# A change to a kernel

A Trainium2 kernel in raw Bass. Each change is traced through the code before it is run; then its result is given, and at the end why.

## The inputs

From the reference program:

~~~python
kernel_name = 'mk_decoder_preln_d4_seqx_r8_71f38a'
~~~

The reference program's inputs, by name, type and shape:

~~~text
x: float32 [32, 64, 128]
ctx_1024: float32 [32, 64, 128]
fside_BxS2_0: float32 [32, 64]
mask_BxS2_ff1: float32 [32, 64]
L0_attn_W: float32 [128, 384]
L0_attn_b: float32 [384]
L0_xattn_ig_kernel: float32 [384, 4]
L0_xattn_ig_bias: float32 [4]
L0_xattn_fg_kernel: float32 [384, 4]
L0_xattn_fg_bias: float32 [4]
L0_xattn_outnorm_weight: float32 [4, 32]
L0_ffn_clip_x: float32 [1]
L0_ffn_clip_down: float32 [1]
L0_ffn_w_gate: float32 [352, 128]
L0_ffn_w_up: float32 [352, 128]
L0_ffn_w_down: float32 [128, 352]
L1_attn_Wq: float32 [128, 128]
L1_attn_bq: float32 [128]
L1_attn_Wk: float32 [128, 128]
L1_attn_bk: float32 [128]
L1_attn_Wv: float32 [128, 128]
L1_attn_bv: float32 [128]
L1_attn_Wo: float32 [128, 128]
L1_attn_bo: float32 [128]
L1_attn_gamma: float32 [16]
L1_xattn_Wq: float32 [128, 128]
L1_xattn_Wk: float32 [128, 32]
L1_xattn_Wv: float32 [128, 32]
L1_xattn_Wo: float32 [128, 128]
L1_xattn_time_bias_weight: float32 []
L1_ffn_ln1_w: float32 [128]
L1_ffn_ln1_b: float32 [128]
L1_ffn_ln2_w: float32 [128]
L1_ffn_ln2_b: float32 [128]
L1_ffn_conv_w: float32 [128, 1, 3]
L1_ffn_attn_w: float32 [128, 384]
L1_ffn_proj_w: float32 [128, 128]
L1_ffn_router_w: float32 [128, 4]
L1_ffn_expert_wv: float32 [4, 128, 1024]
L1_ffn_expert_proj: float32 [4, 512, 128]
L2_attn_W_qkv: float32 [128, 384]
L2_xattn_W: float32 [128, 256]
L2_xattn_b: float32 [128]
L2_ffn_centroids: float32 [8, 128]
L2_ffn_W1: float32 [8, 128, 512]
L2_ffn_b1: float32 [8, 512]
L2_ffn_W2: float32 [8, 512, 128]
L2_ffn_b2: float32 [8, 128]
L3_attn_W_in: float32 [3072, 128]
L3_attn_b_in: float32 [3072]
L3_attn_W_out: float32 [128, 1024]
L3_attn_b_out: float32 [128]
L3_xattn_W_v: float32 [128, 128]
L3_xattn_b_v: float32 [128]
L3_xattn_W_k: float32 [128, 128]
L3_xattn_b_k: float32 [128]
L3_xattn_W_q: float32 [128, 128]
L3_xattn_b_q: float32 [128]
L3_xattn_W_o: float32 [128, 128]
L3_xattn_b_o: float32 [128]
L3_ffn_gate_w: float32 [64, 128]
L3_ffn_gate_b: float32 [64]
L3_ffn_expert_w: float32 [64, 128, 128]
L3_ffn_expert_b: float32 [64, 128]
~~~

## The kernel

This version passes the check below. Parts that the changes do not touch are left out, as marked.

~~~python
from contextlib import ExitStack
from itertools import zip_longest
import numpy as np
import concourse.bass as bass
from concourse import mybir
from concourse.alu_op_type import AluOpType as ALU
ACT = mybir.ActivationFunctionType
F32 = mybir.dt.float32
BF16 = mybir.dt.bfloat16
I32 = mybir.dt.int32
AX = mybir.AxisListType.X
RMAX = bass.bass_isa.ReduceOp.max
NSEQ, SEQ, D = 32, 64, 128
A_GROUPS = 2
HALVES = 2
P = 128
TILES = NSEQ * SEQ // P
TPG = 4
E1, DFF1 = 4, 512
E2, DFF2 = 8, 512
E3 = 64
GROUPS = TILES // TPG
BPG = 2 * TPG
TOK = TPG * P
T2, B2, N2 = TPG // HALVES, BPG // HALVES, TOK // HALVES
# ... lines 26 to 32 left out
QUADS = -(-(NSEQ * SEQ // BLOCK + E3 - 1) // QUAD)
# ... lines 34 to 45 left out
       ("w3q", 1024), ("w3qs", 1024), ("w3k", 1024), ("w3ks", 1024), ("w3v", 1024), ("w3o", 1024),
       ("x3q", 128), ("x3k", 128), ("x3v", 128), ("x3o", 128), ("gate3", 64)]
VECS = [("b0q", 1), ("b0k", 1), ("b1q", 1), ("b1k", 1), ("ln1w", 1), ("ln1b", 1), ("ln2w", 1), ("ln2b", 1),
        ("conv", 3), ("b1g", 32), ("b3q", 8), ("b3qs", 8), ("b3k", 8), ("b3ks", 8), ("b3xq", 1), ("b3xk", 1),
        ("b0v", 128), ("gate0b", 8), ("onw", 128), ("b1v", 64), ("b1o", 128), ("gamma", 16), ("x2bias", 128),
        ("b3v", 512), ("b3o", 128), ("b3xv", 64), ("b3xo", 128), ("gate3b", 64),
        ("clip_x", 1), ("clip_down", 1), ("tbw", 1)]
STEP0 = {"l1x": 0, "l1f": 4, "l3a": 8, "l3x": 12}
D_STEPS, D_SHIFTS = 16, 12
GROUPED = ["l1a", "l1x", "l1f", "l3x"]
SC64 = 64.0 ** -0.5
N_NORMS = {"a": 4, "d": 10}
D_BANKS = (406, 186, 220)
D_OWN = {"a": 122, "act": 24, "dve": 238, "pool": 21}
def offsets(parts):
    at, out = 0, {}
    for name, n in parts:
        out[name] = (at, n)
        at += n
    return out, at
class Signal:
    def __init__(self, sem, per):
        self.sem, self.per, self.made = sem, per, 0
    def at(self, g, k):
        return g * self.per + (k + 1)
class Own:
    def __init__(self, eng, sig, g):
        self.eng, self.sig, self.g, self.last = eng, sig, g, None
    def did(self, ins, sig=None):
        sig = sig or self.sig
        ins.then_inc(sig.sem, 1)
        self.last = (sig, sig.made)
        sig.made += 1
        return ins
    def sync(self):
        sig, k = self.last
        self.eng.wait_ge(sig.sem, sig.at(self.g, k))
class Work:
    def __init__(self, T, xg, xn, xnT, ctxT, qT, kT, soft, probsT, v_tm, t_a, bigD, oraw, vbd0, stats, mv, rstd, veps, mlw,
                 small, peak):
        self.T = T
        self.xg, self.xn, self.xnT, self.ctxT, self.qT, self.kT = xg, xn, xnT, ctxT, qT, kT
        self.soft, self.probsT, self.v_tm, self.t_a = soft, probsT, v_tm, t_a
        self.bigD, self.oraw, self.vbd0, self.mlw = bigD, oraw, vbd0, mlw
        self.stats, self.mv, self.rstd, self.veps, self.small, self.peak = stats, mv, rstd, veps, small, peak
# ... lines 91 to 96 stand in the diff
        self.next, self.claims = 0, [None] * BANKS
        self.fill_no, self.read_no, self.slot, self.reader = {}, {}, {}, {}
        self.counts = {"act": 0, "dve": 0}
    def claim(self, pe, g, key, reader):
        while self.claims[self.next] is not None and self.claims[self.next] not in self.read_no:
            self.next = (self.next + 1) % BANKS
        before = self.claims[self.next]
        if before is not None:
            self.wait_read(pe, g, before)
        self.claims[self.next] = key
        self.slot[key] = self.next
        self.next = (self.next + 1) % BANKS
        self.reader[key] = reader
        return self.psum[:, self.slot[key], :]
# ... lines 111 to 117 left out
    def wait_read(self, eng, g, key):
        reader, k = self.read_no[key]
        eng.wait_ge(self.read[reader].sem, self.read[reader].at(g, k))
    def take(self, eng, g, key):
        eng.wait_ge(self.filled.sem, self.filled.at(g, self.fill_no[key]))
        return self.psum[:, self.slot[key], :]
    def done(self, own, key, ins):
        reader, k = self.read_no[key]
        sig = self.read[reader]
        assert sig.made == k, (key, sig.made, k)
        own.did(ins, sig)
def build(nc, io, out, stop=99):
# ... lines 130 to 133 left out
    with ExitStack() as ctx:
# ... lines 135 to 137 left out
        def sig(name, per):
            name = "_".join(str(n) for n in name) if isinstance(name, tuple) else name
            if name not in sems:
                sems[name] = Signal(ctx.enter_context(nc.semaphore(name)), per)
            assert sems[name].per == per, name
            return sems[name]
# ... lines 144 to 175 left out
        w2a_e = region_b[:, 0:4096].rearrange("p (e f) -> p e f", e=E2)
        w2b_e = region_b[:, 4096:8192].rearrange("p (e c o) -> p e c o", e=E2, c=4)
        qk3 = region_b[:, 0:4096].rearrange("p (k c t) -> p k c t", k=2, c=4)
        vbd3 = region_b[:, 4096:8192].rearrange("p (b c e d) -> p b c e d", b=BPG, c=4, e=2)
# ... lines 180 to 185 left out
        t_a = sb("t_a", [P, 3, TOK])
        t_b = sb("t_b", [P, 3, TOK])
        soft = sb("soft", [P, 4, TOK])
# ... lines 189 to 196 left out
        hpad = sb("hpad", [P, BPG, SEQ + 2])
        tbias = sb("tbias", [P, TILES, SEQ])
# ... lines 199 to 204 left out
        b2sb = sb("b2sb", [E2, D])
# ... lines 206 to 213 left out
        mx = sb("mx", [P, 4, 8])
# ... lines 215 to 224 left out
        bigD = t_b[:, 0:2, :].rearrange("p a t -> p (a t)").rearrange("p (j n) -> p j n", j=TPG)
        ranks = t_b[:, 0:2, :].rearrange("p a (t e) -> p (a t) e", e=E3)
        chosen = soft[:, 0:2, :].rearrange("p a (t e) -> p (a t) e", e=E3)
# ... lines 228 to 240 left out
        W0 = Work(TPG, xg=xg[:, :, :], xn=xn[:, :, :], xnT=xnT[:, :], ctxT=ctxT[:, :], qT=qT[:, :], kT=kT[:, :],
                  soft=soft[:, :, :], probsT=probsT[:, :, :], v_tm=v_tm, t_a=t_a[:, :, :], bigD=bigD, oraw=oraw,
                  vbd0=vbd0, stats=stats[:, :, :], mv=mv[:, :, :], rstd=rstd[:, :], veps=veps[:, :], mlw=mlw, small=small, peak=gm[:, 1:2])
        at = {"a": 2048, "b": BPG * 132, "c": 2048 + TPG * 132}
# ... lines 245 to 252 left out
        W1 = Work(TPG, xg=y_g, xn=in_tiles(room("a", 512)), soft=in_rows(room("a", 2048)), probsT=in_rows(room("a", 2048)),
                  t_a=in_rows(room("a", 1536)), xnT=room("b", TOK), ctxT=room("b", TOK), qT=room("b", TOK), kT=room("b", TOK),
# ... lines 255 to 260 left out
        def half(i):
            T, B, N = slice(T2 * i, T2 * i + T2), slice(B2 * i, B2 * i + B2), slice(N2 * i, N2 * i + N2)
            def tiles(ap):
                return ap.rearrange("p (j e) -> p j e", j=T2)
            W = Work(T2, xg=xg[:, T, :], xn=xn[:, T, :], xnT=xnT[:, N], ctxT=ctxT[:, N], qT=qT[:, N], kT=kT[:, N],
                     soft=soft[:, T, :], probsT=probsT[:, T, :], v_tm=tiles(mT[:, 0, N]), t_a=t_a[:, :, N], bigD=None, oraw=None,
                     vbd0=None, stats=stats[:, T, :], mv=mv[:, T, :], rstd=rstd[:, T], veps=veps[:, T], mlw=None,
                     small=small_of[i], peak=None)
            W.y_g, W.oT, W.t_b, W.mT, W.vbd, W.hpad = y_g[:, T, :], oT[:, N], t_b[:, :, N], mT[:, :, N], vbd[:, B], hpad[:, B, :]
            W.mx, W.rs, W.g4 = mx[:, T, :], rs[:, i, :], g4[:, T, :]
            W.g4b, W.g4c, W.onehot = tiles(qT[:, N2 * i:N2 * i + 128]), tiles(qT[:, N2 * i + 128:N2 * i + 256]), tiles(oT[:, N2 * i:N2 * i + 128])
            W.grouped4 = [t_b[:, 0, N], t_b[:, 1, N], t_b[:, 2, N], qT[:, N]]
            W.gT, W.o_tm = kT[0:E2, N], tiles(t_a[:, 2, N])
            W.acts, W.o3, W.oT3, W.qk3, W.vbd3 = acts[:, :, :, N], o3[:, T, :], oT3[:, :, N], qk3[:, :, :, N], vbd3[:, B]
            return W
        HALF = [half(i) for i in range(HALVES)]
# ... lines 277 to 281 left out
        def bc(ap, shape):
            return ap.to_broadcast(shape)
        S_, A_, B_, C_, D_ = (banks("setup", 9, 0, 9), banks("a", 27 * A_GROUPS, 17 * A_GROUPS, 10 * A_GROUPS), banks("b", 9, 5, 4),
                              banks("c", 1, 0, 1), banks("d", *D_BANKS))
# ... lines 286 to 290 left out
        def settle(eng):
            eng.nop(nofuse=True)
        def step3(W, odd):
            return W.soft[:, :, :].rearrange("p t (q e k) -> p t q e k", q=4, e=2)[:, :, :, odd, :]
# ... lines 295 to 297 left out
        def _(pe):
# ... lines 299 to 306 left out
            def seq(ap, b):
                return ap[:, SEQ * b:SEQ * b + SEQ]
# ... lines 309 to 331 left out
            for i in range(2):
                pe.wait_ge(sig("setup_diag", 2).sem, i + 1)
                full(S_, 0, ("ct_rows", i), C["blockones"], t_a[:, i, :], "dve")
                full(S_, 0, ("mask_rows", i), C["blockones"], t_b[:, i, :], "dve")
            for i, w in enumerate((wg_nat, wu_nat)):
# ... lines 337 to 348 left out
            S_.fill("wds_rows", mm(b[:, 0:P], C["ones"], t_a[:, 2, 0:P]))
            def single_head(B, g, t, wqkv, n_ln, xn_sig, probs, W):
# ... lines 351 to 363 left out
                turn(B, g, (t, "pT"), lambda j: W.soft[:, 0, P * j:P * j + P], T=W.T)
# ... lines 365 to 371 left out
            def program_a(g, s, W):
# ... lines 373 to 375 left out
                yield from single_head(A_, g, t, C["w0_qkv"], 0, XN, sig(("a_probs", s), 1), W)
# ... lines 377 to 405 left out
                def cT(j):
# ... lines 407 to 409 left out
                    for p in range(2):
                        ins = tr(b[:, P * p:P * p + P], W.soft[:, j, P * p:P * p + P])
# ... lines 412 to 424 left out
            with nc.tensor.Fori(0, GROUPS // A_GROUPS) as g:
                take_turns(*(program_a(g, s, WORK[s]) for s in range(A_GROUPS)))
            with nc.tensor.Fori(0, GROUPS) as g:
                def src(j):
                    if j == 0:
                        pe.wait_ge(sig("b_xq", 1).sem, sig("b_xq", 1).at(g, 0))
                    return t_a[:, 1, P * j:P * j + P]
# ... lines 432 to 437 left out
            with nc.tensor.Fori(0, GROUPS) as g:
                b = C_.claim(pe, g, "down", "dve")
# ... lines 440 to 444 left out
                C_.fill("down", ins)
# ... lines 446 to 451 left out
            def mix(g, t, W, i, pT):
# ... lines 453 to 455 left out
                b = psum[:, D_.slot[key], :]
# ... lines 457 to 475 left out
            def softmax_heads(g, t, s, W):
                def scores(i):
                    b = D_.claim(pe, g, (t, "s", i), "dve")
                    wait_grouped(g, (t, "q"), s, i)
                    for tt in range(2):
                        for e in range(2):
                            q = 2 * tt + e
                            ins = mm(b[64 * e:64 * e + 64, 256 * tt:256 * tt + 256], seq(W.grouped4[i], q),
                                     W.mT[:, :, SEQ * q:SEQ * q + SEQ])
                    D_.fill((t, "s", i), ins)
                def probs_turn(i):
                    b = D_.claim(pe, g, (t, "pT", i), "act")
                    EX = sig(("d_exp", s), D_STEPS)
                    pe.wait_ge(EX.sem, EX.at(g, STEP0[t[0]] + i))
                    for p in range(4):
                        ins = tr(b[:, P * p:P * p + P], W.soft[:, i % 2, P * p:P * p + P])
                    D_.fill((t, "pT", i), ins)
                for n in range(6):
                    if n < 4:
                        scores(n)
                    if 1 <= n < 5:
                        probs_turn(n - 1)
                    if n >= 2:
                        i = n - 2
                        D_.wait_read(pe, g, (t, "pT", i))
                        if i == 0:
                            D_.wait_read(pe, g, (t, "v"))
                        mix(g, t, W, i, lambda tt, p, e: W.probsT[:, i % 2, 256 * tt + P * p + 64 * e:256 * tt + P * p + 64 * e + 64])
                    yield
            def program_d(g, s, W):
# ... lines 506 to 571 left out
                def down(e, w):
# ... lines 573 to 630 left out
                D_.wait_read(pe, g, (("l3a", s), "xnT"))
                for hh in range(2):
# ... lines 633 to 649 left out
                    pe.wait_ge(QK.sem, QK.at(g, 8 * hh + 7))
# ... lines 651 to 663 left out
                    for j in range(T2):
                        b = D_.claim(pe, g, (t, "pT", j), "act")
                        EX = sig(("d_exp", s), D_STEPS)
                        pe.wait_ge(EX.sem, EX.at(g, STEP0["l3a"] + 2 * hh + 1))
# ... lines 668 to 741 left out
            with nc.tensor.Fori(0, PASSES) as g:
# ... lines 743 to 748 left out
                def blocks(q):
                    _, columns_of = nc.values_load_multi_w_load_instructions(
# ... lines 751 to 773 left out
        def _(act):
# ... lines 775 to 876 left out
            def softmax_heads(own, g, t, s, W):
                SH, EX = sig(("d_shift", s), D_SHIFTS), sig(("d_exp", s), D_STEPS)
                for n in range(6):
                    if n < 4:
                        p = W.soft[:, n % 2, :]
                        if t[0] == "l3x":
                            D_.wait_read(act, g, (t, "s", n))
                            run(own, p, p, ACT.Exp, EX, scale=SC8)
                        else:
                            act.wait_ge(SH.sem, SH.at(g, STEP0[t[0]] + n))
                            run(own, p, p, ACT.Exp, EX)
                    if 1 <= n < 5:
                        evac(D_, own, g, (t, "pT", n - 1), W.probsT[:, (n - 1) % 2, :])
                    yield
            def program_d(own, g, s, W):
# ... lines 892 to 948 left out
                for e in range(E2):
                    if e >= 2:
                        D_.take(act, g, (t, "down", e - 2))
# ... lines 952 to 954 left out
                    if e == 4:
                        evac(D_, own, g, (t, "gT"), W.gT, N2, rows=slice(0, E2))
                    yield
                yield
                evac(D_, own, g, (("l3a", s), "xnT"), W.xnT, N2)
                yield
                for hh in range(2):
                    t = ("l3a", s, hh)
# ... lines 963 to 965 left out
                    SH, EX = sig(("d_shift", s), D_SHIFTS), sig(("d_exp", s), D_STEPS)
                    for odd in range(2):
                        act.wait_ge(SH.sem, SH.at(g, STEP0["l3a"] + 2 * hh + odd))
                        run(own, step3(W, odd), step3(W, odd), ACT.Exp, EX)
# ... lines 970 to 985 left out
                yield from softmax_heads(own, g, t, s, W)
                evac(D_, own, g, (t, "oT"), W.oT, N2)
            wait_load(act, "sorted_blank")
            with nc.scalar.Fori(0, GROUPS) as g:
                own = Own(act, sig("d_act", D_OWN["act"]), g)
                take_turns(*(program_d(own, g, s, HALF[s]) for s in range(HALVES)))
# ... lines 992 to 1007 left out
        def _(dve):
            V = nc.vector
            def norm_stats(own, g, src, ph, W):
# ... lines 1011 to 1013 left out
                settle(dve)
                for j in range(W.T):
                    own.did(V.bn_aggr(W.mv[:, j, :], W.stats[:, j, :]), sig(ph + "_var", N_NORMS[ph[0]]) if j == W.T - 1 else None)
            def norm_scale(own, g, src, dst, ph, n_rstd, xn_sig, W):
                R = sig(ph + "_rstd", N_NORMS[ph[0]])
                dve.wait_ge(R.sem, R.at(g, n_rstd))
                for j in range(W.T):
                    own.did(V.tensor_scalar(dst[:, j, :], src[:, j, :], W.mv[:, j, 0:1], W.rstd[:, j:j + 1],
                                            ALU.subtract, ALU.mult), xn_sig)
            def first_max(own, W, values, n, hot, made=None):
                shape = [P, W.T, n]
                m = W.small[:, 0, 0:W.T]
                own.did(V.tensor_reduce(m, values, AX, ALU.max))
                own.sync()
                tmp = W.t_a[:, 1, 0:W.T * n].rearrange("p (j e) -> p j e", e=n)
                own.did(V.tensor_tensor(tmp, values, bc(m.unsqueeze(2), shape), ALU.is_equal))
                own.sync()
                own.did(V.tensor_tensor(tmp, tmp, bc(C["desc"][:, 0:n].unsqueeze(1), shape), ALU.mult))
                own.sync()
                m2 = W.small[:, 1, 0:W.T]
                own.did(V.tensor_reduce(m2, tmp, AX, ALU.max))
                own.sync()
                own.did(V.tensor_tensor(hot, tmp, bc(m2.unsqueeze(2), shape), ALU.is_equal), made)
            def heads(ap, h):
                return ap.rearrange("p (h d) -> p h d", h=h)
            def single_head(B, own, g, t, bv, dst, shift, exp, W, probs=None):
                b = B.take(dve, g, (t, "v"))[:, 0:P * W.T]
                v4 = heads(b, W.T)
                if bv is None:
                    B.done(own, (t, "v"), V.tensor_copy(W.v_tm[:, :, :], v4))
                else:
                    B.done(own, (t, "v"), V.tensor_tensor(W.v_tm[:, :, :], v4, bc(bv.unsqueeze(1), [P, W.T, D]), ALU.add))
                b = B.take(dve, g, (t, "s"))[:, 0:P * W.T]
                s4 = heads(W.soft[:, 0, 0:P * W.T], W.T)
                B.done(own, (t, "s"), V.scalar_tensor_tensor(s4, heads(b, W.T), D ** -0.5,
                                                            bc(C["bd_causal"].unsqueeze(1), [P, W.T, P]), ALU.mult, ALU.add))
                own.sync()
                m = W.small[:, 0, 0:W.T]
                own.did(V.tensor_reduce(m, s4, AX, ALU.max))
                own.sync()
                own.did(V.tensor_tensor(s4, s4, bc(m.unsqueeze(2), [P, W.T, P]), ALU.subtract), shift)
                yield
                dve.wait_ge(exp.sem, exp.at(g, 0))
                if probs is not None:
                    own.did(V.tensor_tensor(W.soft[:, 0, :], W.soft[:, 0, :], W.soft[:, 2, :], ALU.subtract))
                    own.sync()
                    own.did(V.scalar_tensor_tensor(W.soft[:, 0, :], W.soft[:, 0, :], 1.0, W.soft[:, 1, :], ALU.add, ALU.mult), probs)
                    own.sync()
                own.did(V.tensor_reduce(W.small[:, 1, 0:W.T], s4, AX, ALU.add))
# ... lines 1063 to 1072 left out
                B.done(own, (t, "o"), ins)
# ... lines 1074 to 1082 left out
            S_.done(own, "ct", V.tensor_copy(small[:, 1, 0:TILES], b[:, 0:TILES]))
            own.sync()
            DG = sig("setup_diag", 2)
            for i in range(2):
                for k, dst in ((1, t_a), (0, t_b)):
                    ins = V.tensor_tensor(heads(dst[:, i, :], 8), bc(C["eye64"].unsqueeze(1), [P, 8, SEQ]),
                                          bc(small[:, k, 8 * i:8 * i + 8].unsqueeze(2), [P, 8, SEQ]), ALU.mult)
                    own.did(ins, DG if k == 0 else None)
            for i in range(2):
                tb = tbias[:, 8 * i:8 * i + 8, :]
                b = S_.take(dve, 0, ("ct_rows", i))
                S_.done(own, ("ct_rows", i), V.tensor_tensor(tb, heads(b, 8), bc(small[:, 1, 8 * i:8 * i + 8].unsqueeze(2), [P, 8, SEQ]), ALU.subtract))
# ... lines 1095 to 1101 left out
                S_.done(own, ("mask_rows", i), V.scalar_tensor_tensor(tb, tb, C["tbw"], heads(b, 8), ALU.mult, ALU.add))
# ... lines 1103 to 1108 left out
            for i, w in enumerate((wg_nat, wu_nat)):
                sc = wsc[0:FF0C, 4 * i:4 * i + 4]
                own.did(V.tensor_reduce(sc, w, AX, ALU.max, apply_absolute_value=True))
# ... lines 1112 to 1116 left out
                own.did(V.tensor_tensor(w, w, bc(small[0:FF0C, 2, 0:4].unsqueeze(2), [FF0C, NCH0, D]), ALU.mult))
# ... lines 1118 to 1120 left out
                own.did(V.tensor_scalar(w, w, MAGIC, None, ALU.subtract), WQ)
            sc = wsc[:, 16:17]
            own.did(V.tensor_reduce(sc, wdn_nat, AX, ALU.max, apply_absolute_value=True))
# ... lines 1124 to 1130 left out
            own.did(V.tensor_scalar(wdn_nat, wdn_nat, MAGIC, None, ALU.subtract), WQ)
            own.did(V.tensor_scalar(t_a[:, 2, 0:P], C["ident"], sc, None, ALU.mult), WQ)
            for i, w in enumerate((wgT, wuT)):
                b = S_.take(dve, 0, ("wT", i))
                S_.done(own, ("wT", i), V.tensor_copy(w[:, :], b[:, 0:FF0]))
            b = S_.take(dve, 0, ("wT", 2))
            S_.done(own, ("wT", 2), V.tensor_copy(wdT[:, :, :], heads(b[0:FF0C, :], NCH0)))
            b = S_.take(dve, 0, "wds_rows")
            S_.done(own, "wds_rows", V.tensor_copy(wdsB[:, :], b[:, 0:P]))
# ... lines 1140 to 1146 left out
            def program_a(own, g, s, W):
# ... lines 1148 to 1155 left out
                yield from single_head(A_, own, g, ("l0a", s), C["b0v"], W.xg, sig(("a_shift", s), 1), sig(("a_exp", s), 1), W,
# ... lines 1157 to 1160 left out
                A_.done(own, (t, "ctx_gates"), V.tensor_tensor(ctx_gates, b[:, 0:32].rearrange("p (j k) -> p j k", j=TPG),
                                                               bc(C["gate0b"].unsqueeze(1), [P, TPG, 8]), ALU.add))
# ... lines 1163 to 1167 left out
                A_.done(own, (t, "gates"), V.tensor_tensor(gates, b[:, 0:32].rearrange("p (j k) -> p j k", j=TPG), ctx_gates, ALU.add))
# ... lines 1169 to 1174 left out
                own.did(V.scalar_tensor_tensor(ml(3), gates[:, :, 4:8], 0.0, ml(2), ALU.min, ALU.subtract), sig(("a_logf", s), 1))
                b = A_.take(dve, g, (t, "cum"))
                A_.done(own, (t, "cum"), V.tensor_copy(W.mlw[:, 4, :], b[:, 0:16]))
                own.sync()
                own.did(V.tensor_tensor(ml(5), gates[:, :, 0:4], ml(4), ALU.subtract))
                own.sync()
                own.did(V.tensor_tensor(W.bigD[:, :, :].rearrange("p j (h t) -> p (j h) t", h=4),
                                        bc(C["eye64"].unsqueeze(1), [P, 16, SEQ]),
                                        bc(W.mlw[:, 5, :].unsqueeze(2), [P, 16, SEQ]), ALU.mult), sig(("a_wdiag", s), 1))
                yield
                def log_decay(j):
                    b = A_.take(dve, g, (t, "w", j))
                    sd = heads(W.soft[:, j, 0:256], 4)
                    A_.done(own, (t, "w", j), V.tensor_tensor(sd, heads(b[:, 0:256], 4), bc(C["causal"].unsqueeze(1), [P, 4, SEQ]), ALU.add))
                    own.sync()
                    own.did(V.tensor_reduce(W.mlw[:, 6, 4 * j:4 * j + 4], sd, AX, ALU.max))
                    own.sync()
                    own.did(V.tensor_tensor(sd, sd, bc(W.mlw[:, 6, 4 * j:4 * j + 4].unsqueeze(2), [P, 4, SEQ]), ALU.subtract),
                            sig(("a_dshift", s), 4))
                def weigh(j):
                    dve.wait_ge(sig(("a_dlog", s), 4).sem, sig(("a_dlog", s), 4).at(g, j))
                    own.did(V.tensor_tensor(W.soft[:, j, 256:512], W.soft[:, j, 256:512], W.probsT[:, j, 256:512], ALU.mult))
                    own.did(V.tensor_tensor(W.soft[:, j, 0:256], W.soft[:, j, 0:256], W.bigD[:, j, :], ALU.subtract))
                    own.sync()
                    own.did(V.scalar_tensor_tensor(W.soft[:, j, 0:256], W.soft[:, j, 0:256], 1.0, W.soft[:, j, 256:512],
# ... lines 1200 to 1207 left out
                h = heads(W.t_a[:, 0, :], 16)
                sq = heads(W.t_a[:, 1, :], 16)
                o16 = W.oraw[:, :, :, 0:32].rearrange("p j h d -> p (j h) d")
                def per_head(i):
                    return bc(W.mlw[:, i, :].unsqueeze(2), [P, 16, 32])
                own.did(V.scalar_tensor_tensor(ml(7), W.oraw[:, :, :, 32], -1.0, W.oraw[:, :, :, 32], ALU.mult, ALU.max))
                own.did(V.tensor_reduce(W.mlw[:, 6, :], o16, AX, ALU.add))
# ... lines 1215 to 1220 left out
                own.did(V.tensor_tensor(h, o16, per_head(6), ALU.subtract))
# ... lines 1222 to 1226 left out
                own.did(V.tensor_reduce(W.mlw[:, 8, :], sq, AX, ALU.add))
# ... lines 1228 to 1233 left out
                own.did(V.tensor_tensor(heads(W.t_a[:, 0, :], 4), heads(W.t_a[:, 0, :], 4), bc(C["onw"].unsqueeze(1), [P, TPG, D]), ALU.mult))
# ... lines 1235 to 1240 left out
                own.did(V.tensor_tensor(W.xg[:, :, :], W.xg[:, :, :], heads(W.t_a[:, 0, :], 4), ALU.add))
                own.sync()
                settle(dve)
# ... lines 1244 to 1248 left out
                own.did(V.tensor_reduce(W.peak, W.xn[:, :, :].rearrange("p j d -> p (j d)"), AX, ALU.max, apply_absolute_value=True))
# ... lines 1250 to 1252 left out
            with V.Fori(0, GROUPS // A_GROUPS) as g:
                own = Own(dve, sig("a_dve", D_OWN["a"]), g)
                take_turns(*(program_a(own, g, s, WORK[s]) for s in range(A_GROUPS)))
# ... lines 1256 to 1266 left out
            with V.Fori(0, GROUPS) as g:
                own = Own(dve, sig("b_dve", 2), g)
                own.did(V.tensor_scalar(t_a[:, 0, :], xn_all[:, bass.ds(g * TOK, TOK)], gm[:, 1:2], 127.0, ALU.mult, ALU.min))
                own.sync()
                own.did(V.tensor_scalar(t_a[:, 1, :], t_a[:, 0, :], -128.0, MAGIC, ALU.max, ALU.add), sig("b_xq", 1))
                for c in range(NCH0):
                    b = B_.take(dve, g, ("up", c))
                    B_.wait_read(dve, g, ("gate", c))
                    B_.done(own, ("up", c), V.scalar_tensor_tensor(
                        h_all[:, c, bass.ds(g * TOK, TOK)], b[0:FF0C, :], wsc[0:FF0C, 12 + c:13 + c], soft[0:FF0C, c, :],
                        ALU.mult, ALU.mult))
                own.sync()
                settle(dve)
# ... lines 1280 to 1289 left out
            with V.Fori(0, GROUPS) as g:
# ... lines 1291 to 1295 left out
                b = C_.take(dve, g, "down")
                y = heads(t_a[:, 0, :], TPG)
                C_.done(own, "down", V.scalar_tensor_tensor(y, heads(b, TPG), gm[:, 2:3], bc(wdsB[:, :].unsqueeze(1), [P, TPG, D]),
# ... lines 1299 to 1303 left out
            def values(own, g, t, W, bias):
                b = D_.take(dve, g, (t, "v"))
                for e in range(2):
# ... lines 1307 to 1311 left out
                    else:
                        ins = V.tensor_tensor(o, i, bc(bias[r, :].rearrange("p (q d) -> p q d", q=8).unsqueeze(1), [64, B2, 8, 8]), ALU.add)
                    if e == 0:
                        own.did(ins)
                D_.done(own, (t, "v"), ins)
            def head_out(own, g, t, W):
                b = D_.take(dve, g, (t, "o"))
                o = b[:, 0:288].rearrange("p (h d) -> p h d", h=32)
                dst = heads(W.o_tm.rearrange("p t d -> p (t d)"), 32)
                if t[0] == "l1a":
                    dve.wait_ge(sig("decay_ready", 1).sem, 1)
                    own.did(V.tensor_copy(W.rs.rearrange("p (t h) -> p t h", t=2), bc(decay[:, :].unsqueeze(1), [P, 2, 16])))
                else:
                    own.did(V.reciprocal(W.rs, o[:, :, 8]))
                own.sync()
                D_.done(own, (t, "o"), V.tensor_tensor(dst, o[:, :, 0:8], bc(W.rs.unsqueeze(2), [P, 32, 8]), ALU.mult))
            def add_out(own, g, key, dst):
                b = D_.take(dve, g, key)
                D_.done(own, key, V.tensor_tensor(dst, dst, heads(b[:, 0:N2], T2), ALU.add))
                own.sync()
            def add_bias(own, dst, bias):
                own.sync()
                own.did(V.tensor_tensor(dst, dst, bc(bias.unsqueeze(1), [P, T2, D]), ALU.add))
                own.sync()
# ... lines 1336 to 1360 stand in the diff
                for j in range(T2):
                    ins = V.scalar_tensor_tensor(dst[:, j, :], b[:, P * j:P * j + P], gate[:, j, e:e + 1], dst[:, j, :],
                                                 ALU.mult, ALU.add)
                    if j < T2 - 1:
                        own.did(ins)
                D_.done(own, (t, "down", e), ins)
            def program_d(own, g, s, W):
                XN = sig(("d_xn", s), T2 * 9)
                ph = "d%d" % s
                tiles = bass.ds(g * TPG + s * T2, T2)
                own.did(V.tensor_copy(W.xg, x_all[:, tiles, :]))
                own.sync()
                norm_stats(own, g, W.xg, ph, W)
                yield
                t = ("l1a", s)
                norm_scale(own, g, W.xg, W.xn, ph, 0, XN, W)
                yield
                values(own, g, t, W, C["b1v"])
                add_bias(own, W.xg, C["b1o"])
                yield
                for n in range(5):
                    if n < 4:
# ... lines 1383 to 1390 stand in the diff
                yield
                t = ("l1x", s)
                norm_scale(own, g, W.xg, W.xn, ph, 1, XN, W)
                yield
                values(own, g, t, W, None)
                yield
                mask = bc(tbias[:, tiles, :].unsqueeze(2), [P, 2, 4, SEQ])
                yield from softmax_heads(own, g, t, s, W, mask)
                yield
                add_out(own, g, (t, "out"), W.xg)
# ... lines 1401 to 1406 left out
                t = ("l1f", s)
# ... lines 1408 to 1412 left out
                own.did(V.tensor_scalar(xs, W.hpad[:, :, 0:SEQ], conv[:, 0:1], None, ALU.mult))
                own.sync()
                own.did(V.scalar_tensor_tensor(xs, W.hpad[:, :, 1:SEQ + 1], conv[:, 1:2], xs, ALU.mult, ALU.add))
                own.sync()
                own.did(V.scalar_tensor_tensor(xs, W.hpad[:, :, 2:SEQ + 2], conv[:, 2:3], xs, ALU.mult, ALU.add), sig(("d_conv", s), 1))
                b = D_.take(dve, g, (t, "qk"))
                src = b.rearrange("p (j h d) -> p j h d", j=2, h=32)
                dst = W.t_b[:, 0:2, :].rearrange("p j (h d) -> p j h d", h=32)
                tmp = W.t_a[:, 0:2, :].rearrange("p j (h d) -> p j h d", h=32)
                for j in range(T2):
                    def table(name, a, z):
                        return bc(C[name][:, a:z].unsqueeze(1), [P, 32, z - a])
# ... lines 1425 to 1429 left out
                D_.done(own, (t, "qk"), ins)
                own.sync()
                own.did(V.tensor_tensor(W.t_b[:, 0:2, :], W.t_b[:, 0:2, :], W.t_a[:, 0:2, :], ALU.add), sig(("d_rope8", s), 1))
# ... lines 1433 to 1435 left out
                yield from softmax_heads(own, g, t, s, W, causal2)
# ... lines 1437 to 1445 left out
                D_.done(own, (t, "router"), V.tensor_copy(lg, heads(b[:, 0:T2 * E1], T2)))
# ... lines 1447 to 1449 left out
                for e in range(E1 + 1):
                    if e < E1:
                        for c in range(4):
# ... lines 1453 to 1455 left out
                            D_.done(own, (t, "val", e, c), V.tensor_tensor(W.acts[:, e % 2, c, :], W.t_b[:, n % 3, :], b[:, 0:N2], ALU.mult))
# ... lines 1457 to 1467 left out
                own.did(V.tensor_reduce(W.small[:, 5, 0:B2], heads(W.ctxT, B2), AX, ALU.add))
                own.sync()
                own.did(V.tensor_scalar(heads(W.t_a[:, 0, :], B2), bc(W.small[:, 5, 0:B2].unsqueeze(2), [P, B2, SEQ]), 1.0 / SEQ,
                                        None, ALU.mult), sig(("d_ctxmean", s), 1))
                yield
                yield from single_head(D_, own, g, ("l2a", s), None, W.xg, sig(("d_shift2", s), 1), sig(("d_exp2", s), 1), W)
# ... lines 1474 to 1481 left out
                t = ("l2m", s)
# ... lines 1483 to 1485 left out
                D_.done(own, (t, "cent"), V.tensor_scalar(W.g4[:, :, 0:E2], heads(b[:, 0:T2 * E2], T2), -1.0, 88.0, ALU.mult, ALU.min))
# ... lines 1487 to 1490 left out
                gt, g2 = W.g4[:, :, 0:E2], W.g4b[:, :, 0:E2]
# ... lines 1492 to 1495 left out
                one1 = W.onehot[:, :, 0:E2]
                first_max(own, W, gt, E2, one1)
# ... lines 1498 to 1500 left out
                one2 = W.g4c[:, :, 0:E2]
                first_max(own, W, g2, E2, one2)
# ... lines 1503 to 1507 left out
                own.did(V.tensor_reduce(W.small[:, 2, 0:T2], one2, AX, ALU.add))
# ... lines 1509 to 1511 left out
                own.did(V.tensor_tensor(one2, one2, bc(W.small[:, 3, 0:T2].unsqueeze(2), [P, T2, E2]), ALU.mult), sig(("d_gates2", s), 1))
                own.sync()
                for e in range(E2 + 1):
# ... lines 1515 to 1519 left out
                    if e < E2:
# ... lines 1521 to 1527 left out
                QK = sig(("d_rope64", s), 16)
                for hh in range(2):
                    t = ("l3a", s, hh)
                    for k, names in enumerate((("b3q", "b3qs"), ("b3k", "b3ks"))):
                        for c in range(4):
                            n = 8 * hh + 4 * k + c
                            if n >= 3:
                                dve.wait_ge(QK.sem, QK.at(g, n - 3))
                            for i, (buf, table) in enumerate(((W.t_a, "sinF" if k else "sinFq"), (W.t_b, "cosF" if k else "cosFq"))):
                                b = D_.take(dve, g, (t, "p", k, c, i))
                                D_.done(own, (t, "p", k, c, i), V.scalar_tensor_tensor(
                                    heads(buf[:, n % 3, :], B2), heads(b[:, 0:N2], B2), C[names[i]][:, 4 * hh + c:4 * hh + c + 1],
                                    bc(C[table].unsqueeze(1), [P, B2, SEQ]), ALU.add, ALU.mult))
                        yield
                    if hh == 0:
                        dve.wait_ge(sig("d_vbd3_zero", 1).sem, sig("d_vbd3_zero", 1).at(g, 0))
                    for i in range(T2):
                        b = D_.take(dve, g, (t, "v", i))
                        for e in range(2):
                            r = slice(64 * e, 64 * e + 64)
                            bias = C["b3v"][r, 256 * hh:256 * hh + 256].rearrange("p (q d) -> p q d", q=4)
                            ins = V.tensor_tensor(W.vbd3[r, 2 * i:2 * i + 2, :, e, :],
                                                  b[r, :].rearrange("p (s q d) -> p s q d", s=2, q=4),
                                                  bc(bias.unsqueeze(1), [64, 2, 4, 64]), ALU.add)
                            if e == 0:
                                own.did(ins)
                        D_.done(own, (t, "v", i), ins)
                    yield
                    for odd in range(2):
                        soft_step(own, g, (t, "s", odd), s, odd, step3(W, odd), causal2, W)
                    yield
                    EX = sig(("d_exp", s), D_STEPS)
                    dve.wait_ge(EX.sem, EX.at(g, STEP0["l3a"] + 2 * hh + 1))
                    for j in range(T2):
                        own.did(V.tensor_reduce(W.rs[:, 8 * j:8 * j + 8], heads(W.soft[:, j, :], 8), AX, ALU.add))
# ... lines 1563 to 1566 left out
                    for j in range(T2):
                        b = D_.take(dve, g, (t, "o", j))
                        D_.done(own, (t, "o", j), V.tensor_tensor(heads(W.o3[:, j, :], 8), heads(b, 8),
                                                                  bc(W.rs[:, 16 + 8 * j:24 + 8 * j].unsqueeze(2), [P, 8, 64]), ALU.mult))
# ... lines 1571 to 1581 left out
                yield from softmax_heads(own, g, t, s, W, None)
                yield
                add_out(own, g, (t, "out"), W.xg)
                settle(dve)
                own.did(V.tensor_copy(x_all[:, tiles, :], W.xg))
                own.sync()
            with V.Fori(0, GROUPS) as g:
                own = Own(dve, sig("d_dve", D_OWN["dve"]), g)
                take_turns(*(program_d(own, g, s, HALF[s]) for s in range(HALVES)))
# ... lines 1591 to 1598 left out
            for q in range(GROUPS):
                dve.wait_ge(sig("e_rstd", GROUPS).sem, q + 1)
                for j in range(TPG * q, TPG * q + TPG):
                    own.did(V.tensor_scalar(xn_keep[:, j, :], x_all[:, j, :], e_mv[:, j, 0:1], e_rstd[:, j:j + 1],
                                            ALU.subtract, ALU.mult), sig("e_xn", TILES))
            for q in range(GROUPS):
                b = R_.take(dve, 0, ("gate", q))
                R_.done(own, ("gate", q), V.tensor_tensor(g4[:, :, :], heads(b[:, 0:TPG * E3], TPG),
                                                          bc(C["gate3b"].unsqueeze(1), [P, TPG, E3]), ALU.add))
# ... lines 1608 to 1610 left out
            sums = [t_a[:, 0, 2 * E3 * i:2 * E3 * (i + 1)] for i in range(2)]
            own.did(V.memset(t_a[:, 0, 0:4 * E3], 0.0))
            own.did(V.memset(tiles_before[:, 0, :], 0.0))
            own.sync()
            for i in range(2):
# ... lines 1616 to 1622 left out
                R_.done(own, ("count", i), ins)
                own.sync()
                b = R_.take(dve, 0, ("rank", i))
                R_.done(own, ("rank", i), V.tensor_tensor(ranks[:, 8 * i:8 * i + 8, :], tiles_before[:, 8 * i:8 * i + 8, :],
# ... lines 1627 to 1632 left out
            own.did(V.tensor_scalar(nb, nb, MAGIC, None, ALU.subtract))
# ... lines 1634 to 1643 left out
            own.did(V.tensor_tensor(small[:, 2, :], ends, nb, ALU.subtract))
            own.did(V.memset(small[:, 0, 0:32], 0.0))
            own.sync()
            own.did(V.tensor_reduce(small[:, 0, 0:1], small[:, 3, :], AX, ALU.add))
# ... lines 1648 to 1650 left out
            own.did(V.tensor_tensor(ranks[:, :, :], ranks[:, :, :], bc(small[:, 2, :].unsqueeze(1), shape), ALU.add))
# ... lines 1652 to 1654 left out
            own.did(V.tensor_reduce(small[:, 4, 0:TILES], ranks[:, :, :], AX, ALU.add))
# ... lines 1656 to 1658 left out
            R_.done(own, "block", V.tensor_copy(block_w, b[0:1, 0:P]))
            for q in range(GROUPS):
                b = R_.take(dve, 0, ("bias", q))
                xs = x_all[:, TPG * q:TPG * q + TPG, :]
                R_.done(own, ("bias", q), V.tensor_tensor(xs, xs, heads(b, TPG), ALU.add))
            with V.Fori(0, PASSES) as g:
                own = Own(dve, sig("e_loop_dve", 0), g)
                for q in range(QPP):
                    b = E_.take(dve, g, ("y", q, 1))
                    E_.done(own, ("y", q, 1), V.tensor_copy(y_blocks[:, q, 512:1024], b[0:BLOCK, :]))
# ... lines 1669 to 1674 left out
        def _(pool):
            G = nc.gpsimd
            def root(own, g, ph, n, W):
                VS = sig(ph + "_var", N_NORMS[ph[0]])
                pool.wait_ge(VS.sem, VS.at(g, n))
                own.did(G.tensor_tensor(W.veps[:, :], W.mv[:, :, 1], eps_c[:, 0:W.T], ALU.add))
                own.sync()
                own.did(G.tensor_tensor(W.rstd[:, :], W.veps[:, :], neghalf[:, 0:W.T], ALU.pow), sig(ph + "_rstd", N_NORMS[ph[0]]))
            own = Own(pool, sig("setup_pool", 12), 0)
            own.did(G.memset(neghalf[:, :], -0.5))
            own.did(G.memset(eps_c[:, :], 1e-5))
            own.did(G.memset(C_tiny, 2.0 ** -60))
            own.did(G.memset(C_negmagic, -MAGIC), sig("pool_constants", 1))
            own.did(G.memset(vbd[:, :, :, :, :], 0.0))
            for W in WORK:
                own.did(G.memset(W.vbd0[:, :, :, :, :], 0.0))
            own.did(G.memset(hpad[:, :, :], 0.0))
            own.sync()
            for e in range(2):
                own.did(G.memset(vbd[64 * e:64 * e + 64, :, :, e, 8:9], 1.0))
            for e in range(2):
                for s, W in enumerate(WORK):
                    own.did(G.memset(W.vbd0[64 * e:64 * e + 64, :, :, e, 32:33], 1.0),
# ... lines 1698 to 1701 left out
            own.did(G.tensor_tensor(decay[:, :], C["gamma"], bc(C["pos"], [P, 16]), ALU.pow), sig("decay_ready", 1))
            with G.Fori(0, GROUPS // A_GROUPS) as g:
                own = Own(pool, sig("a_pool", 3 * A_GROUPS), g)
                for n in range(4):
                    for s, W in enumerate(WORK):
                        if n == 2:
                            VS = sig("a%d_var" % s, N_NORMS["a"])
                            pool.wait_ge(VS.sem, VS.at(g, 2))
                            own.did(G.tensor_tensor(W.mlw[:, 0, :], W.mlw[:, 8, :], neghalf[:, :], ALU.pow),
                                    sig("a%d_rstd" % s, N_NORMS["a"]))
                        else:
                            root(own, g, "a%d" % s, n, W)
            pool.wait_ge(sig("a_max", A_GROUPS).sem, GROUPS)
# ... lines 1715 to 1747 stand in the diff
                pool.wait_ge(sig("e_var", GROUPS).sem, q + 1)
                own.did(G.tensor_tensor(e_veps[:, r], e_mv[:, r, 1], eps_c[:, :], ALU.add))
                own.sync()
                own.did(G.tensor_tensor(e_rstd[:, r], e_veps[:, r], neghalf[:, 0:TPG], ALU.pow), sig("e_rstd", GROUPS))
            pool.wait_ge(sig("e_slots", 1).sem, 1)
            wait_load(pool, "sorted_blank")
            row_of = [bass.IndirectOffsetOnAxis(ap=slot_of[:, t:t + 1], axis=0) for t in range(TILES)]
            for t in range(TILES):
                G.indirect_dma_start(sorted_dram, row_of[t], xn_keep[:, t, :], None).then_inc(sig("scattered", 16 * TILES).sem, 16)
            pool.wait_ge(loaded("y_out", QPP).sem, 16 * QPP * PASSES)
            for t in range(TILES):
                G.indirect_dma_start(y_back[:, t, :], None, y_dram, row_of[t]).then_inc(sig(("gathered", t // TPG), 16 * TPG).sem, 16)
        @block.sync
        def _(sp):
# ... lines 1762 to 1780 left out
            for i, W in enumerate(WORK):
# ... lines 1782 to 1784 left out
            for i, W in enumerate(WORK):
                load_vbd0(("vbd0", i), i, W)
            zeros = hpad[:, :, :].rearrange("p s t -> p (s t)")[:, 0:D]
            dma(sorted_dram.rearrange("(t p) d -> p t d", p=P), bc(zeros.unsqueeze(1), [P, SLOTS // P, D]), "sorted_blank")
# ... lines 1789 to 1791 left out
            with sp.Fori(0, GROUPS // A_GROUPS) as g:
                for i, W in enumerate(WORK):
                    A_.take(sp, g, (("l0x", i), "qk", 3))
                    load_ctxT(("ctxT_a", i), (g + 1) * A_GROUPS + i, W)
                for i, W in enumerate(WORK):
# ... lines 1797 to 1803 left out
            C_.take(sp, GROUPS - 1, "down")
            load_exp2()
            with sp.Fori(0, GROUPS - 1) as g:
                D_.take(sp, g, (("l3a", HALVES - 1, 1), "o", T2 - 1))
                load_exp2()
                D_.take(sp, g, (("l3x", HALVES - 1), "v"))
                load_ctxT("ctxT_d", g + 1)
            D_.take(sp, GROUPS - 1, (("l3a", HALVES - 1, 1), "o", T2 - 1))
# ... lines 1812 to 1815 left out
            def pass_out(g, more):
                def reload(q):
                    if more:
                        E_.take(sp, g, ("T", q))
                        settle(sp)
                        load_sorted(g + 1, q)
                reload(0)
                for q in range(QPP):
                    if q + 1 < QPP:
                        reload(q + 1)
                    for i in range(2):
                        E_.wait_read(sp, g, ("y", q, i))
                        settle(sp)
# ... lines 1829 to 1847 left out
def tables():
    r = np.arange(P)
    pos = r % SEQ
    seq = r // SEQ
    same = seq[:, None] == seq[None, :]
    k = np.arange(SEQ)
    t = {"ident": np.eye(P), "bd_causal": np.where(same & (pos[None, :] <= pos[:, None]), 0.0, NEG),
# ... lines 1855 to 1859 left out
         "before": r[:, None] < r[None, :], "row": r[:, None], "pos": pos[:, None], "desc": np.broadcast_to(64.0 - k, (P, SEQ))}
# ... lines 1861 to 1869 left out
    return np.concatenate([np.asarray(t[n], np.float32) for n, _ in CONSTS], axis=1)
def columns(parts, given):
    for n, w in parts:
        assert given[n].shape == (P, w), (n, given[n].shape)
    return np.ascontiguousarray(np.concatenate([given[n] for n, _ in parts], axis=1))
def kernel(**inputs):
    import concourse.bacc as bacc
    from concourse.bass_utils import run_bass_kernel_spmd
# ... lines 1878 to 1925 left out
    flat = ctx.reshape(NSEQ * SEQ, D)
    ctxT = np.concatenate([flat.T, flat[0:A_GROUPS * TOK].T], axis=1)
    cv = np.concatenate([ctx, ctx[0:A_GROUPS * BPG]], axis=0).reshape(NSEQ + A_GROUPS * BPG, SEQ, 2, 2, 32)
# ... lines 1929 to 1932 left out
    def chunks(w):
        e, _, o = w.shape
        return w.reshape(e, 4, P, o).transpose(2, 0, 1, 3).reshape(P, -1)
    sent = {
        "x": a["x"].reshape(NSEQ * SEQ, D), "consts": tables(), "wa": columns(W_A, wa), "wd": columns(W_D, wd),
# ... lines 1938 to 1947 left out
    out = nc.dram_tensor("out_dram", (NSEQ, SEQ, D), F32, kind="ExternalOutput").ap()
# ... lines 1949 to 1953 left out
~~~

## The check

Each version is built for the chip and then run in the instruction-level simulator with its race detector on. The run must end, and the outputs must be finite and agree with the reference within bounds. A version can fail by a data race, a semaphore race, a deadlock, NaN or inf, wrong values, a read of memory that it has not written, or a refusal by the build. The simulator fills memory that was never written with NaN and refuses most reads of bytes that still belong to an earlier tile.

## Change 1, to the kernel above

~~~diff
--- before.py
+++ after.py
@@ -91,6 +91,9 @@
 def take_turns(*programs):
     for _ in zip_longest(*programs):
         pass
+def pause(steps):
+    for _ in range(steps):
+        yield
 class Banks:
     def __init__(self, filled, act_read, dve_read, psum):
         self.filled, self.read, self.psum = filled, {"act": act_read, "dve": dve_read}, psum
@@ -1336,25 +1339,23 @@
             def soft_step(own, g, key, s, slot, p, mask, W):
                 b = D_.take(dve, g, key).rearrange("p (t h k) -> p t h k", t=2, h=4)
                 m = W.mx[:, slot, :].rearrange("p (t h) -> p t h", t=2)
-                m_all = bc(m.unsqueeze(3), [P, 2, 4, SEQ])
                 if mask is None:
                     own.did(V.tensor_reduce(m, b, AX, ALU.max))
                     own.sync()
-                    D_.done(own, key, V.tensor_tensor(p, b, m_all, ALU.subtract))
+                    D_.done(own, key, V.tensor_tensor(p, b, bc(m.unsqueeze(3), [P, 2, 4, SEQ]), ALU.subtract))
                     return
                 D_.done(own, key, V.tensor_tensor(p, b, mask, ALU.add))
                 own.sync()
-                own.did(V.tensor_reduce(m, p, AX, ALU.max))
-                own.sync()
-                own.did(V.tensor_tensor(p, p, m_all, ALU.subtract), sig(("d_shift", s), D_SHIFTS))
+                own.did(V.tensor_reduce(m, p, AX, ALU.max), sig(("d_max", s), D_SHIFTS))
             causal2 = bc(C["causal"].unsqueeze(1).unsqueeze(1), [P, 2, 4, SEQ])
             def softmax_heads(own, g, t, s, W, mask):
                 for n in range(6):
                     if n < 4:
                         soft_step(own, g, (t, "s", n), s, n % 2, W.soft[:, n % 2, :].rearrange("p (t h k) -> p t h k", t=2, h=4),
                                   mask, W)
-                    yield
-                head_out(own, g, t, W)
+                    if n == 5:
+                        head_out(own, g, t, W)
+                    yield
             def combine(own, g, t, e, dst, gate):
                 b = D_.take(dve, g, (t, "down", e))
                 own.sync()
@@ -1383,8 +1384,9 @@
                         b = D_.take(dve, g, (t, "s", n))
                         D_.done(own, (t, "s", n), V.tensor_tensor(heads(W.probsT[:, n % 2, :], 8), heads(b, 8),
                                                                   bc(C["tri01"].unsqueeze(1), [P, 8, SEQ]), ALU.mult))
-                    yield
-                head_out(own, g, t, W)
+                    else:
+                        head_out(own, g, t, W)
+                    yield
                 yield
                 add_out(own, g, (t, "out"), W.xg)
                 norm_stats(own, g, W.xg, ph, W)
@@ -1715,33 +1717,61 @@
             G.partition_all_reduce(gm[:, 3:4], gm[:, 0:1], P, RMAX).then_inc(sig("max_x", 1).sem, 1)
             pool.wait_ge(sig("b_max", 1).sem, GROUPS)
             G.partition_all_reduce(gm[:, 3:4], gm[:, 0:1], P, RMAX).then_inc(sig("max_h", 1).sem, 1)
+            def program_d(own, g, s, W):
+                def norm(n):
+                    root(own, g, "d%d" % s, n, W)
+                def less_max(k, slot, p):
+                    MX = sig(("d_max", s), D_SHIFTS)
+                    pool.wait_ge(MX.sem, MX.at(g, k))
+                    m = W.mx[:, slot, :].rearrange("p (t h) -> p t h", t=2)
+                    own.did(G.tensor_tensor(p, p, bc(m.unsqueeze(3), [P, 2, 4, SEQ]), ALU.subtract), sig(("d_shift", s), D_SHIFTS))
+                def softmax_heads(name):
+                    for n in range(4):
+                        less_max(STEP0[name] + n, n % 2, W.soft[:, n % 2, :].rearrange("p (t h k) -> p t h k", t=2, h=4))
+                        yield
+                norm(0)
+                yield from pause(9)
+                norm(1)
+                yield from pause(3)
+                yield from softmax_heads("l1x")
+                yield from pause(3)
+                norm(2)
+                yield
+                norm(3)
+                yield from pause(4)
+                yield from softmax_heads("l1f")
+                yield from pause(3)
+                for n, steps in ((4, 6), (5, 4), (6, 2), (7, 10)):
+                    norm(n)
+                    yield from pause(steps)
+                norm(8)
+                if s == HALVES - 1:
+                    D_.take(pool, g, (("l2m", s), "down", E2 - 1))
+                    settle(pool)
+                    for e in range(2):
+                        own.did(G.memset(vbd3[64 * e:64 * e + 64, :, :, 1 - e, :], 0.0), sig("d_vbd3_zero", 1) if e else None)
+                        own.sync()
+                        settle(pool)
+                yield from pause(2)
+                for hh in range(2):
+                    t = ("l3a", s, hh)
+                    for k in range(2):
+                        if hh and not k:
+                            D_.take(pool, g, (("l3a", s, 0), "s", 1))
+                        for c in range(4):
+                            n = 8 * hh + 4 * k + c
+                            D_.wait_read(pool, g, (t, "p", k, c, 1))
+                            own.did(G.tensor_tensor(W.qk3[:, k, c, :], W.t_a[:, n % 3, :], W.t_b[:, n % 3, :], ALU.add),
+                                    sig(("d_rope64", s), 16))
+                        yield
+                    yield
+                    for odd in range(2):
+                        less_max(STEP0["l3a"] + 2 * hh + odd, odd, step3(W, odd))
+                    yield from pause(4)
+                norm(9)
             with G.Fori(0, GROUPS) as g:
                 own = Own(pool, sig("d_pool", D_OWN["pool"]), g)
-                def roots(n):
-                    for s, W in enumerate(HALF):
-                        root(own, g, "d%d" % s, n, W)
-                for n in range(8):
-                    roots(n)
-                for s in range(HALVES):
-                    D_.take(pool, g, (("l2m", s), "down", E2 - 1))
-                settle(pool)
-                for e in range(2):
-                    own.did(G.memset(vbd3[64 * e:64 * e + 64, :, :, 1 - e, :], 0.0), sig("d_vbd3_zero", 1) if e else None)
-                    own.sync()
-                    settle(pool)
-                roots(8)
-                for hh in range(2):
-                    for k in range(2):
-                        for s, W in enumerate(HALF):
-                            t = ("l3a", s, hh)
-                            if hh and not k:
-                                D_.take(pool, g, (("l3a", s, 0), "s", 1))
-                            for c in range(4):
-                                n = 8 * hh + 4 * k + c
-                                D_.wait_read(pool, g, (t, "p", k, c, 1))
-                                own.did(G.tensor_tensor(W.qk3[:, k, c, :], W.t_a[:, n % 3, :], W.t_b[:, n % 3, :], ALU.add),
-                                        sig(("d_rope64", s), 16))
-                roots(9)
+                take_turns(*(program_d(own, g, s, HALF[s]) for s in range(HALVES)))
             own = Own(pool, sig("e_pool", GROUPS), 0)
             for q in range(GROUPS):
                 r = slice(TPG * q, TPG * q + TPG)
~~~

### Trace

1. The hunks, in order.
   - A new generator `pause(steps)` that only yields.
   - DVE `soft_step`: on the masked path the subtraction leaves DVE, and `tensor_reduce` into `W.mx[:, slot]` now increments `("d_max", s)` (per 12) instead of the default semaphore. On the unmasked path only `m_all` is inlined.
   - DVE `softmax_heads` and the l1a loop: `head_out` moves inside the loop, one turn earlier.
   - Pool: `roots(n)` over both halves becomes a generator `program_d` per half. It has ten `norm`s, twelve `less_max` (reads `mx`, rewrites `soft`, increments `("d_shift", s)`), the `vbd3` memsets under `s == HALVES - 1`, and the `qk3` additions.
   - `D_OWN`, `D_BANKS`, `D_SHIFTS` and `N_NORMS` do not appear in any hunk.

2. `d_shift` count per half and iteration. The pool side has l1x 4 (`STEP0` 0..3), l1f 4 (4..7), and l3a 2 per `hh` (8, 9, 10, 11). That is 12, equal to `D_SHIFTS = 12`. ScalarE waits `SH.at(g, STEP0[t[0]] + n)`, that is 12g + index + 1, and the pool issues them in that index order. `d_max` gets its 12 increments from the same masked `soft_step` calls. l3x passes mask `None` and touches neither semaphore. Both counts close.

3. Does the pool read `p` and `m` after their writers? DVE does `D_.done(own, key, V.tensor_tensor(p, b, mask, ALU.add))`, then `own.sync()`, then the reduce with `d_max`. The pool waits `MX.at(g, k)`. The reduce only starts after the add has completed, so one wait covers both buffers. The operands are SBUF tiles (`soft`, `mx`), never PSUM, so GpSimd may touch them; the Trainium skill's PSUM page bars it only from PSUM. The subtraction is elementwise within a partition, so each Q7 core stays on its own 16 partitions.

4. Can `mx` slot n%2 be overwritten while the pool still reads it? DVE writes slot 0 again at n = 2, after `D_.take` of `("s", 2)`. PE issues `scores(2)` in turn 2, after `probs_turn(0)` in turn 1. That one waits `EX.at(g, STEP0 + 0)`, and the exponential waits the pool's `d_shift`. The chain closes within a head set.

5. Of the two `D_.take` waits before the `vbd3` memset, only half 1's `(("l2m", 1), "down", 7)` remains. Are half 0's reads of `w2b_e` (the same bytes, `region_b[:, 4096:8192]`) finished? `filled` is one counter for all D banks, raised by PE matmuls, and the skill's tensor engine page says matmuls complete in program order. Half 0's turn comes before half 1's if both programs run in lockstep; the PE lines that place `down` are left out, but `take_turns` at the same step gives that order. No fault is shown here.

6. Pool default-semaphore count: does it still equal `D_OWN["pool"] = 21`? Each `root` makes one default increment (the `veps` add) and one `rstd`. Ten norms on two halves give 20. The memset with `e = 0` gives 1 and the one with `e = 1` goes to `d_vbd3_zero`. `less_max` and the `qk3` additions use named semaphores. The norm list is 0, 1, 2, 3, 4, 5, 6, 7, 8, 9, so the total is 21 and it closes.

7. DVE default-semaphore count: does it still equal `D_OWN["dve"] = 238`? Before, the masked path ran `own.did(V.tensor_reduce(m, p, AX, ALU.max))` with no second argument. In `did`, `sig = sig or self.sig` sent it to `d_dve`. The subtraction went to `d_shift`. After, the reduce goes to `d_max`. Each masked call therefore loses exactly one `d_dve` increment.
   - Masked calls per half: l1x 4, l1f 4, l3a 2 × 2 = 4, total 12. Two halves give 24.
   - The other DVE hunks add no increment: `head_out` is moved, still once per call, and the unmasked reduce still uses the default.

8. Was 238 the exact count before? Several DVE lines are left out, so the total cannot be summed. The protocol fixes it, though. `at` is `g * per + (k + 1)`. Fewer real increments than `per` would block the first `sync` of g = 1, and more would let the syncs of g ≥ 1 pass before their instruction completed. The skill's Vector page says the DRAIN does not make a same-engine read-after-write safe, so a surplus would leave unordered accesses. The passing kernel runs all `GROUPS = 4` trips, so 238 was exact and the new number is 238 − 24 = 214.

9. Following g = 0 on DVE: `per` is multiplied by 0, so each `sync` waits k + 1 with k counted by the Python `made`, which agrees with the real increments. Iteration 0 is unaffected and ends with `d_dve` = 214.
   - g = 1, first instruction: `own.did(V.tensor_copy(W.xg, x_all[:, tiles, :]))`, k = 0. The semaphore becomes 215.
   - Next `own.sync()` waits for 1 × 238 + 0 + 1 = 239.
   - Only DVE instructions increment `d_dve`, since `Own(dve, sig("d_dve", ...), g)` is its only printed user. DVE is stopped on this wait, so nothing can supply the missing 24.
   - ScalarE, PE and the pool then wait for DVE's `var`, `xn` and bank reads of g = 1.

10. Could an assertion catch the mismatch first? The printed checks are `sems[name].per == per` and `sig.made == k` in `Banks.done`. The first compares per with per, and the one printed use still says 238. The second concerns the bank read signals, whose counts do not change. No printed line compares `made` with `per`, and after the pool's loop the text goes straight to the `e_pool` `Own`. An unseen check is not relied on.

11. Remaining places. `head_out` one turn earlier on DVE only changes the order of DVE work around PE's last `mix`. In turn n = 5, PE issues `mix(3)` and DVE then takes `"o"`, so half 0 can complete without half 1. The pool's `pause` counts decide only interleaving, and parts of the DVE schedule they must match are left out. A misfit would stall as well, in the same class as step 9.

12. Weighing: data order for the moved subtraction closes (steps 3 and 4), and the pool and `d_shift` counts close (2 and 6). The DVE count does not: `D_OWN["dve"]` stays at 238 while 24 increments moved to `d_max`. The wait for 239 at the start of the second trip meets a semaphore at 215 on every schedule. The forecast is a hang in the D loop at g = 1.

Verdict before the run: it deadlocks (chance of passing: 4 in 100).

### Result

The version deadlocked.

~~~text
DeadlockException: Deadlock detected!
simulate(): machine quiescent with 11 timeline(s) still parked — deadlock:
  Core 0: DVE waits for an instruction of its own.
  The program has branches, so an instruction said to be still to come may never run.
  Core 0: DVE is stuck at I-6162 (BNStats, kernel.py:1015): d_dve (Sem228) is 215 and must be >= 239. DVE I-6148 (TensorCopy, kernel.py:1372) adds 1 on each pass of its loop, and DVE is stuck in that loop at I-6162; 213 more instructions would add to it.
  Core 0: PL is stuck at I-8533 (TensorTensor, kernel.py:1682): d0_var (Sem229) is 10 and must be >= 11. DVE I-6169 (BNStatsAggregate, kernel.py:1019) adds 1 on each pass of its loop, and DVE is stuck in that loop at I-6162; 9 more instructions would add to it.
  Core 0: PE is stuck at I-580 (Matmult, kernel.py:307): d_xn_0 (Sem141) is 18 and must be >= 19. DVE I-6195 (TensorScalarPtr, kernel.py:1024) adds 1 on each pass of its loop, and DVE is stuck in that loop at I-61
~~~

## Trying a fix

Steps 7 to 9 found it: DVE, stuck at I-6162, sees `d_dve` at 215 = 214 + 1 and needs 239 = 238 + 1; the message's 213 remaining additions plus I-6148 also make 214. `D_OWN["dve"]` must follow the 24 reduces moved to `d_max`.

~~~diff
--- before.py
+++ after.py
@@ -57,5 +57,5 @@
 N_NORMS = {"a": 4, "d": 10}
 D_BANKS = (406, 186, 220)
-D_OWN = {"a": 122, "act": 24, "dve": 238, "pool": 21}
+D_OWN = {"a": 122, "act": 24, "dve": 214, "pool": 21}
 def offsets(parts):
     at, out = 0, {}
~~~

With 214 per trip, the wait at the start of trip 1 becomes 215, exactly what the copy supplies, and later trips close alike. The pool's 21 needs no edit. The pool waits for `d0_var` 11 after ten in trip 0, so its new order has run one trip. A race between trips or a misplaced `vbd3` memset could still show; the printed chains order both, so a pass is likely. Chance of passing: 88 in 100.

The patched version passed the check.

The run confirms the constant: each trip adds 214 to `d_dve`. The patch cures the fault, adds no order and gives up none of the change; the printed code shows no other constant to mend. The patched version was not run on a chip. The forecast's "the printed chains order both" goes too far: for the `vbd3` memset, the PE lines that place `down` are left out. No run tested the moved `head_out` or the `pause` counts alone.

## Why change 1 failed

The rule is in `at`, which returns `g * self.per + (k + 1)`: `per` has to equal the increments that the semaphore really receives in one trip, and an increment sent to another semaphore no longer counts there. The subtraction moved to the pool still counts on `d_shift`, because it kept that semaphore. Before the change, the masked reduces themselves stood on `d_dve` and made its constant right. On a chip (not run) the same wait could not be met either, since every increment still missing stands behind it on DVE, so the kernel would hang.

The trace in hindsight. The forecast was right, and for the real cause. Steps 7 and 9 decided it, and both hold. The last sentence of step 1 is false as worded: `D_SHIFTS` stands in changed lines and `D_OWN["pool"]` in a context line; the definitions of the constants lie outside the hunks.

Step 8 could not sum the old constant because DVE lines are left out, and inferred it from the passing run; the patched version bears that out. Step 5 rested on left-out PE lines for the order of `down`, and step 11 left the `pause` alignment open, its "A misfit would stall as well" being a guess. The patched version keeps both pieces of code, so the check meets no fault in either; the result also leaves the counts of steps 2 and 6 standing.

To carry over. When a change adds, drops or moves an increment inside a loop whose waits are `g * per + k + 1`, recount the increments per trip of each semaphore that lost or gained one and compare with its constant; trip 0 hides the error, so work out the first wait of trip 1.
